# A change to a kernel

A Trainium2 kernel in Tile for eight cores. Each change is traced through the code before it is run; then its result is given, and at the end why.

## The inputs

From the reference program:

~~~python
kernel_name = 'mk_decoder_postln_d1_seqx_r4_7e9924'
~~~

The reference program's inputs, by name, type and shape, before any split over the cores:

~~~text
x: bfloat16 [4, 1024, 256]
ctx_1024: bfloat16 [4, 77, 256]
L0_attn_w_q: bfloat16 [256, 256]
L0_attn_w_k: bfloat16 [256, 256]
L0_attn_w_v: bfloat16 [256, 256]
L0_attn_w_o: bfloat16 [256, 256]
L0_xattn_Wq: bfloat16 [256, 256]
L0_xattn_bq: bfloat16 [256]
L0_xattn_Wk: bfloat16 [256, 256]
L0_xattn_bk: bfloat16 [256]
L0_xattn_Wv: bfloat16 [256, 256]
L0_xattn_bv: bfloat16 [256]
L0_ffn_gate_w: bfloat16 [256, 8]
L0_ffn_gate_b: bfloat16 [8]
L0_ffn_w1: bfloat16 [8, 256, 1024]
L0_ffn_b1: bfloat16 [8, 1024]
L0_ffn_w2: bfloat16 [8, 1024, 256]
L0_ffn_b2: bfloat16 [8, 256]
~~~

## The kernel

This version passes the check below. Lines that stand in the diff are not repeated here, as marked.

~~~python
import concourse.bass as bass
import concourse.tile as tile
from concourse import mybir
from concourse.masks import make_identity
F32 = mybir.dt.float32
F16 = mybir.dt.float16
BF = mybir.dt.bfloat16
I32 = mybir.dt.int32
ACT = mybir.ActivationFunctionType
ALU = mybir.AluOpType
AX = mybir.AxisListType
ET = mybir.EngineType
B8 = ("core_a", "core_b")
def input_shard_spec():
    return {"x": (B8, None, None), "ctx_1024": (B8, None, None)}
def kernel(tc, ins, outs):
    nc = tc.nc
    V, S, T, G = nc.vector, nc.scalar, nc.tensor, nc.gpsimd
    pid = nc.sync.partition_id()
    half = pid % 2
# ... lines 21 to 28 stand in the diff
    def ldw(key, nm, eng):
        raw[key] = sb([128, 2, 256], BF, "w_" + key)
        eng.dma_start(out=raw[key][:], in_=ins[nm][:, :].rearrange("(t p) d -> p t d", p=128))
    ldw("q", "L0_attn_w_q", nc.scalar)
    ldw("k", "L0_attn_w_k", nc.scalar)
    nc.sync.dma_start(out=xs[:, 0:4, :], in_=x[0, bass.ds(half * 512, 512), :].rearrange("(p t) d -> p t d", p=128))
    nc.sync.dma_start(out=xs[:, 4:8, :], in_=x[0, bass.ds(512 - half * 512, 512), :].rearrange("(p t) d -> p t d", p=128))
    ldw("v", "L0_attn_w_v", nc.sync)
    ldw("o", "L0_attn_w_o", nc.sync)
    ctx = sb([77, 256], BF, "ctx")
    nc.sync.dma_start(out=ctx[:], in_=ins["ctx_1024"][0])
    for nm in ("Wq", "Wk", "Wv"):
        ldw("c" + nm, "L0_xattn_" + nm, nc.sync)
    bq = sb([128, 2, 1], BF, "bq")
    bk = sb([128, 2, 1], BF, "bk")
    bv = sb([1, 256], BF, "bv")
    gw = sb([128, 2, 8], BF, "gw")
    gb = sb([1, 8], BF, "gb")
    b2 = sb([8, 256], BF, "b2")
    w1 = sb([128, 8, 2, 1024], BF, "w1")
    w2 = sb([128, 8, 8, 256], BF, "w2")
    b1z = sb([128, 1024], BF, "b1z")
    sel = sb([128, 8, 256], BF, "sel")
    with nc.allow_non_contiguous_dma(reason="small"):
        nc.sync.dma_start(out=bq[:], in_=ins["L0_xattn_bq"][:].rearrange("(t p o) -> p t o", p=128, o=1))
        nc.sync.dma_start(out=bk[:], in_=ins["L0_xattn_bk"][:].rearrange("(t p o) -> p t o", p=128, o=1))
    nc.sync.dma_start(out=bv[:], in_=ins["L0_xattn_bv"][:].rearrange("(o d) -> o d", o=1))
    nc.sync.dma_start(out=gw[:], in_=ins["L0_ffn_gate_w"][:, :].rearrange("(t p) e -> p t e", p=128))
    nc.sync.dma_start(out=gb[:], in_=ins["L0_ffn_gate_b"][:].rearrange("(o d) -> o d", o=1))
    nc.sync.dma_start(out=b2[:], in_=ins["L0_ffn_b2"][:, :])
    idb = sb([128, 128], BF, "idb")
    make_identity(nc, idb[:])
    KT = sb([128, 4, 1024], F16, "KT")
    Qz = sb([128, 4, 2, 512], F16, "Qz")
    VA = sb([128, 8, 16, 32], F16, "VA")
    G.memset(VA[:].rearrange("p a b c -> p (a b c)").bitcast(F32), 0.0)
    G.memset(VA[:, :, :, 16:17], 1.0)
    mk = sb([128, 2], F32, "mk")
    for a in range(2):
        for r in range(4):
            V.memset(mk[32 * r:32 * r + 32, a:a + 1], 1.0 if r % 2 == a else 0.0)
    wT = {}
    for nm in ("q", "k"):
        wT[nm] = sb([128, 2, 16, 32], BF, "wT_" + nm)
        V.memset(wT[nm][:].rearrange("p a b c -> p (a b c)").bitcast(F32), 0.0)
    for nm in ("v", "cWq"):
        wT[nm] = sb([128, 2, 256], BF, "wT_" + nm)
    wo = sb([128, 2, 16, 32], BF, "wo")
    woT = sb([128, 4, 256], BF, "woT")
    blk = sb([128, 128], F32, "blk")
    V.memset(blk[:], 0.0)
    for j in range(4):
        V.memset(blk[32 * j:32 * j + 32, 32 * j + 16:32 * j + 17], 1.0)
    ones = sb([1, 128], BF, "ones")
    V.memset(ones[:], 1.0)
    one16 = sb([128, 1], F32, "one16")
    V.tensor_reduce(one16[:], idb[:, 16:128:32], axis=AX.X, op=ALU.add)
    onesb = sb([128, 128], BF, "onesb")
    V.memset(onesb[:], 1.0)
    mhalf = sb([128, 2], F32, "mhalf")
# ... lines 89 to 95 stand in the diff
            q = p[:, dh, :, 0] if pro else ms([128, 4, 128], BF, "tpx")[:]
            for t in range(4):
                T.transpose(q[:, t, :], xs[:, 4 * c + t, dh * 128:(dh + 1) * 128], idb[:])
            o = xT[:, dh, c * 512:(c + 1) * 512].rearrange("p (t f) -> p t f", t=4)
            if dh == 0 or not pro:
                V.tensor_copy(o, q)
            else:
                S.activation(o, q, ACT.Copy)
    def wt(key):
        p = ms([128, 2, 2, 128], BF, "tpw")
        for dh in range(2):
            for ot in range(2):
                T.transpose(p[:, dh, ot, :], raw[key][:, ot, dh * 128:(dh + 1) * 128], idb[:])
        if key == "q":
            S.activation(wT[key][:, :, :, 0:16], p[:].rearrange("p a o (h d) -> p a (o h) d", d=16), ACT.Copy)
        elif key == "k":
            V.tensor_copy(wT[key][:, :, :, 0:16], p[:].rearrange("p a o (h d) -> p a (o h) d", d=16))
        else:
            V.tensor_copy(wT[key][:], p[:].rearrange("p a o d -> p a (o d)"))
    ksum = sb([128, 4], F32, "ksum")
    def wg(nm, g, dh):
        return wT[nm][:, dh, 4 * g:4 * g + 4, :].rearrange("p h d -> p (h d)")
    def proj_k(g, c, act=False):
        kp = ps.tile([128, 512], F32, name="kp", tag="avB", bufs=1) if act else ms([128, 512], F32, "kp")
        for dh in range(2):
            T.matmul(kp[:], lhsT=wg("k", g, dh), rhs=xT[:, dh, c * 512:(c + 1) * 512], start=dh == 0, stop=dh == 1)
        if c == 0:
            V.tensor_reduce(ksum[:, g:g + 1], kp[:, 0:256], axis=AX.X, op=ALU.add, apply_absolute_value=True)
        if act:
            S.activation(KT[:, g, c * 512:(c + 1) * 512], kp[:], ACT.Identity, bias=one16[:])
        else:
            V.tensor_scalar(KT[:, g, c * 512:(c + 1) * 512], kp[:], one16[:], None, op0=ALU.add)
    qps = {}
    def proj_q1(g, act=False):
        qp = ps.tile([128, 512], F32, name="qp", tag="avA", bufs=1) if act else ms([128, 512], F32, "qp")
        for dh in range(2):
            T.matmul(qp[:], lhsT=wg("q", g, dh), rhs=xT[:, dh, 0:512], start=dh == 0, stop=False, skip_group_check=True)
        aq = wk.tile([128, 512], F16, name="aq")
        if act:
            S.activation(aq[:], qp[:], ACT.Abs)
        else:
            V.tensor_copy(aq[:], qp[:])
            aqi = aq[:].bitcast(mybir.dt.uint16)
            V.tensor_single_scalar(aqi, aqi, 0x7FFF, op=ALU.bitwise_and)
        qps[g] = qp, aq
    def proj_q2(g, act=False):
        qp, aq = qps.pop(g)
        bl = wk.tile([128, 128], F16, name="bl")
        V.tensor_scalar(bl[:], blk[:], ksum[:, g:g + 1], -2.0 / 256.0, op0=ALU.mult, op1=ALU.mult)
        T.matmul(qp[:], lhsT=bl[:], rhs=aq[:], start=False, stop=True, skip_group_check=True)
        if act:
            for cs in (slice(0, 256), slice(256, 512)):
                V.tensor_scalar(Qz[:, g, 0, cs], qp[:, cs], mk[:, 0:1], None, op0=ALU.mult)
                S.activation(Qz[:, g, 1, cs], qp[:, cs], ACT.Copy, scale=mk[:, 1:2])
        else:
            qt = wk.tile([128, 512], F16, name="qt")
            V.tensor_copy(qt[:], qp[:])
            V.tensor_scalar(Qz[:, g, 0, :], qt[:], mk[:, 0:1], None, op0=ALU.mult)
            V.tensor_scalar(Qz[:, g, 1, :], qt[:], mk[:, 1:2], None, op0=ALU.mult)
    def proj_v(kt):
        vp = ms([128, 2, 256], F32, "vp")
        for k2 in range(2):
            for dh in range(2):
                T.matmul(vp[:, k2, :], lhsT=xT[:, dh, (kt + k2) * 128:(kt + k2 + 1) * 128], rhs=wT["v"][:, dh, :],
                         start=dh == 0, stop=dh == 1)
        V.tensor_copy(VA[:, kt:kt + 2, :, 0:16], vp[:].rearrange("p k (h d) -> p k h d", d=16))
    ctxT = sb([128, 2, 77], BF, "ctxT")
    bkf = sb([128, 2, 1], F32, "bkf")
    K2T = sb([128, 2, 77], F16, "K2T")
    V2 = sb([77, 256], F16, "V2")
    GT = sb([128, 2, 77], F16, "GT")
    gbr = sb([1, 77], F16, "gbr")
    idh = sb([128, 128], F16, "idh")
    iotaf = sb([128, 128], F32, "iotaf")
    iob = sb([128, 128], BF, "iob")
    pidx = sb([128, 1], F32, "pidx")
    triu = sb([128, 128], BF, "triu")
    yb = [sb([128, 2, 2, 128], BF, "yb%d" % i) for i in range(2)]
    def late_consts():
        V.tensor_copy(idh[:], idb[:])
        G.iota(iotaf[:], [[1, 128]], base=0, channel_multiplier=0, allow_small_or_imprecise_dtypes=True)
        G.iota(pidx[:], [[0, 1]], base=0, channel_multiplier=1, allow_small_or_imprecise_dtypes=True)
        G.tensor_copy(iob[:], iotaf[:])
        V.tensor_scalar(triu[:], iotaf[:], pidx[:], None, op0=ALU.is_gt)
        G.memset(b1z[:], 0.0)
        nc.sync.dma_start(out=b1z[0:8, :], in_=ins["L0_ffn_b1"][:, :])
        for i in range(2):
            G.memset(yb[i][:].rearrange("p a t s -> p (a t s)"), 0.0)
        G.tensor_copy(sel[:], idb[:, 0:8].unsqueeze(2).broadcast_to([128, 8, 256]))
        G.tensor_copy(bkf[:], bk[:])
    def out_weights():
        G.memset(wo[:].rearrange("p a b c -> p (a b c)").bitcast(F32), 0.0)
        G.tensor_copy(wo[:, :, :, 0:16], raw["o"][:].rearrange("p t (h d) -> p t h d", d=16))
        yield
        for ot in range(2):
            p = ms([128, 4, 128], BF, "tpo")
            for g in range(4):
                T.transpose(p[:, g, :], wo[:, ot, 4 * g:4 * g + 4, :].rearrange("p h d -> p (h d)"), idb[:])
            V.tensor_copy(woT[:, :, ot * 128:(ot + 1) * 128], p[:])
            yield
    def context():
        wt("cWq")
        p = ms([128, 2, 128], BF, "tpc")
        for dh in range(2):
            T.transpose(p[:, dh, 0:77], ctx[:, dh * 128:(dh + 1) * 128], idb[:77, :77])
        V.tensor_copy(ctxT[:], p[:, :, 0:77])
        yield
        p = ms([128, 2, 77], F32, "k2p")
        for oh in range(2):
            for dh in range(2):
                T.matmul(p[:, oh, :], lhsT=raw["cWk"][:, dh, oh * 128:(oh + 1) * 128], rhs=ctxT[:, dh, :],
                         start=dh == 0, stop=dh == 1)
        for oh in range(2):
            V.tensor_scalar(K2T[:, oh, :], p[:, oh, :], bkf[:, oh, :], None, op0=ALU.add)
        yield
        p = ms([77, 256], F32, "v2p")
        for dh in range(2):
            T.matmul(p[:], lhsT=ctxT[:, dh, :], rhs=raw["cWv"][:, dh, :], start=dh == 0, stop=False)
        T.matmul(p[:], lhsT=ones[:, :77], rhs=bv[:], start=False, stop=True)
        V.tensor_copy(V2[:], p[:])
        yield
        p = ms([128, 2, 77], F32, "gp")
        for dh in range(2):
            for oh in range(2):
                T.matmul(p[:, dh, :], lhsT=wT["cWq"][:, oh, dh * 128:(dh + 1) * 128], rhs=K2T[:, oh, :],
                         start=oh == 0, stop=oh == 1)
        V.tensor_copy(GT[:], p[:])
        p = ms([1, 77], F32, "gbp")
        for oh in range(2):
# ... lines 225 to 232 stand in the diff
        def run_av(q):
            c, g, i, P = q
            q0, nq = CH[c]
            nk = 256 // nq
            if i == 0:
                cur["av"] = [ps.tile([128, nq], F32, name="av%d" % r, tag="av" + "AB"[r], bufs=1) for r in range(2)]
            av = cur["av"]
            for k in range(nk):
                kt = nk * i + k
                for j in range(4):
                    for r in range(2):
                        T.matmul(av[r][32 * j:32 * j + 32, :], lhsT=VA[64 * r:64 * r + 64, kt, 4 * g + j, :],
                                 rhs=P[64 * r:64 * r + 64, j // 2, k, j % 2, :], start=kt == 0, stop=kt == 7,
                                 skip_group_check=True, tile_position=(64 * r, 32 * j))
            if kt == 7:
                s = wk.tile([128, nq], F32, name="avs")
                V.tensor_copy(s[:], av[0][:])
# ... lines 250 to 258 stand in the diff
            for g in range(4):
                for i in range(8 // nk):
                    sc = ps.tile([128, 2, nk, 2, nq], F32, name="sc", tag="sc")
                    for k in range(nk):
                        kt = nk * i + k
                        for cc in range(4):
                            for r in range(2):
                                T.matmul(sc[32 * cc:32 * cc + 32, r, k],
                                         lhsT=KT[64 * r:64 * r + 64, g, kt * 128 + 32 * cc:kt * 128 + 32 * cc + 32],
                                         rhs=Qz[64 * r:64 * r + 64, g, :, q0:q0 + nq], start=True, stop=True,
                                         skip_group_check=True, tile_position=(64 * r, 32 * cc))
# ... lines 270 to 368 stand in the diff
        cnt = wk.tile([1, 8], F32, name="cnt")
# ... lines 370 to 438 stand in the diff
                else:
                    V.tensor_copy(o, i)
# ... lines 441 to 589 stand in the diff
                                           repeat="R p f -> S p R f")
# ... lines 591 to 598 stand in the diff
        xt(0, True)
        proj_q1(0, True)
# ... lines 601 to 630 stand in the diff
~~~

## The check

Each version is built for the chip and then run in the instruction-level simulator with its race detector on. The run must end, and the outputs must be finite and agree with the reference within bounds. A version can fail by a data race, a semaphore race, a deadlock, NaN or inf, wrong values, a read of memory that it has not written, or a refusal by the build. The simulator fills memory that was never written with NaN and refuses most reads of bytes that still belong to an earlier tile. Tile gives a tile its slot at its first write; tiles of one tag take their slots in the order in which the code first writes them, while other ready work may be reordered; a deadlock over slots is found when the kernel is built.

## Change 1, to the kernel above

~~~diff
--- before.py
+++ after.py
@@ -21,8 +21,8 @@
     cst = tc.alloc_tile_pool(name="cst", bufs=1)
     wk = tc.alloc_tile_pool(name="wk", bufs=2)
     ps = tc.alloc_tile_pool(name="ps", bufs=2, space=bass.MemoryType.PSUM)
-    def sb(shape, dt, name):
-        return cst.tile(shape, dt, name=name)
+    def sb(shape, dt, name, tag=None):
+        return cst.tile(shape, dt, name=name, tag=tag or name)
     x = ins["x"]
     xs = sb([128, 8, 256], BF, "xs")
     raw = {}
@@ -89,7 +89,7 @@
     V.memset(mhalf[:], -0.5)
     def ms(shape, dt, name):
         return ps.tile(shape, dt, name=name, tag="ms")
-    xT = sb([128, 2, 1024], BF, "xT")
+    xT = sb([128, 2, 1024], BF, "xT", "early")
     def xt(c, pro=False):
         p = ps.tile([128, 2, 4, 2, 128], BF, name="tpx", tag="sc") if pro else None
         for dh in range(2):
@@ -225,8 +225,9 @@
             T.matmul(p[:], lhsT=bq[:, oh, :], rhs=K2T[:, oh, :], start=oh == 0, stop=oh == 1)
         V.tensor_copy(gbr[:], p[:])
         yield
-    CH = [(0, 256), (256, 256)]
+    CH = [(0, 256), (256, 128), (384, 128)]
     AO = sb([128, 4, 512], F16, "AO")
+    RL = sb([128, 4, 16], F32, "RL")
     def attention():
         pend = []
         cur = {}
@@ -250,9 +251,9 @@
                 V.tensor_tensor(s[:], s[:], av[1][:], op=ALU.add)
                 lb = wk.tile([128, nq], F32, name="avl")
                 V.transpose(lb[:], s[:])
-                rr = wk.tile([128, nq // 32, 1], F32, name="rr")
-                V.reciprocal(rr[:, :, 0], lb[:, 16::32])
-                V.transpose(lb[:], rr[:].broadcast_to([128, nq // 32, 32]))
+                rr = RL[:, g, q0 // 32:(q0 + nq) // 32]
+                V.reciprocal(rr, lb[:, 16::32])
+                V.transpose(lb[:], rr.unsqueeze(2).broadcast_to([128, nq // 32, 32]))
                 G.tensor_tensor(AO[:, g, q0:q0 + nq], s[:], lb[:], op=ALU.mult)
         for c, (q0, nq) in enumerate(CH):
             nk = 256 // nq
@@ -270,99 +271,103 @@
                     P = wk.tile([128, 2, nk, 2, nq], BF, name="P", bufs=3)
                     S.activation(P[:], sc[:], ACT.Exp, scale=0.25)
                     pend.append((c, g, i, P))
+                    ended = None
                     if len(pend) > 2:
-                        run_av(pend.pop(0))
-                    yield
-        while pend:
-            run_av(pend.pop(0))
-        yield
-    x2s = [sb([128, 2, 256], F16, "x2s%d" % c) for c in range(2)]
-    res = [sb([128, 2, 256], BF, "res%d" % c) for c in range(2)]
-    def norm(y3, nm, dst):
-        mv = wk.tile([128, 2, 2], F32, name="mv" + nm)
-        for t in range(2):
+                        q = pend.pop(0)
+                        run_av(q)
+                        if q[1] == 3 and (q[2] + 1) * (256 // CH[q[0]][1]) == 8:
+                            ended = q[0]
+                    yield ended
+        for q in pend:
+            run_av(q)
+        yield len(CH) - 1
+    x2s = [sb([128, n // 128, 256], F16, "x2s%d" % c) for c, (_, n) in enumerate(CH)]
+    res = [sb([128, n // 128, 256], BF, "res%d" % c) for c, (_, n) in enumerate(CH)]
+    def norm(nt, y3, nm, dst):
+        mv = wk.tile([128, nt, 2], F32, name="mv" + nm)
+        for t in range(nt):
             st = wk.tile([128, 6], F32, name="st" + nm)
             V.bn_stats(st[:], y3[:, t, :])
             V.bn_aggr(mv[:, t, :], st[:])
-        ve = wk.tile([128, 2], F32, name="ve" + nm)
+        ve = wk.tile([128, nt], F32, name="ve" + nm)
         V.tensor_scalar_add(ve[:], mv[:, :, 1], 1e-5)
-        rs = wk.tile([128, 2], F32, name="rs" + nm)
-        G.tensor_tensor(rs[:], ve[:], mhalf[:], op=ALU.pow)
-        for t in range(2):
+        rs = wk.tile([128, nt], F32, name="rs" + nm)
+        G.tensor_tensor(rs[:], ve[:], mhalf[:, 0:nt], op=ALU.pow)
+        for t in range(nt):
             V.tensor_scalar(dst[:, t, :], y3[:, t, :], mv[:, t, 0:1], rs[:, t:t + 1], op0=ALU.subtract, op1=ALU.mult)
-    def transp(src, dst):
-        p = ms([128, 2, 2, 128], F16, "tpa")
-        for dh in range(2):
-            for t in range(2):
+    def transp(nt, src, dst):
+        p = ms([128, 2, nt, 128], F16, "tpa")
+        for dh in range(2):
+            for t in range(nt):
                 T.transpose(p[:, dh, t, :], src[:, t, dh * 128:(dh + 1) * 128], idh[:])
         V.tensor_copy(dst[:], p[:].rearrange("p a t f -> p a (t f)"))
     st = {}
     def chain(c):
-        cs = slice(2 * c, 2 * c + 2)
-        p = ms([128, 2, 256], F32, "op")
-        q0 = CH[c][0]
-        for t in range(2):
+        q0, nq = CH[c]
+        nt = nq // 128
+        t0 = q0 // 128
+        k = 0.55 + 0.225 * nt
+        p = ms([128, nt, 256], F32, "op")
+        for t in range(nt):
             for g in range(4):
                 T.matmul(p[:, t, :], lhsT=AO[:, g, q0 + t * 128:q0 + (t + 1) * 128], rhs=woT[:, g, :],
                          start=g == 0, stop=g == 3)
-        y = wk.tile([128, 2, 256], F32, name="y", tag="y", bufs=1)
-        V.tensor_tensor(y[:], p[:], xs[:, cs, :], op=ALU.add)
-        x1h = wk.tile([128, 2, 256], F16, name="x1h")
-        norm(y, "1", x1h)
-        yield
-        yield
-        x1T = wk.tile([128, 2, 256], F16, name="x1T")
-        transp(x1h, x1T)
-        yield
-        sp = ms([128, 2, 77], F32, "sp")
-        for t in range(2):
+        y = wk.tile([128, nt, 256], F32, name="y", tag="y", bufs=1)
+        V.tensor_tensor(y[:], p[:], xs[:, t0:t0 + nt, :], op=ALU.add)
+        x1h = wk.tile([128, nt, 256], F16, name="x1h")
+        norm(nt, y, "1", x1h)
+        yield 0.25 * nt, 4.3 * k
+        x1T = wk.tile([128, 2, nq], F16, name="x1T")
+        transp(nt, x1h, x1T)
+        yield 0.15 * nt, 0.9
+        sp = ms([128, nt, 77], F32, "sp")
+        for t in range(nt):
             for dh in range(2):
                 T.matmul(sp[:, t, :], lhsT=x1T[:, dh, t * 128:(t + 1) * 128], rhs=GT[:, dh, :], start=dh == 0, stop=False)
             T.matmul(sp[:, t, :], lhsT=ones[:], rhs=gbr[:], start=False, stop=True)
-        mx = wk.tile([128, 2], F32, name="mx")
+        mx = wk.tile([128, nt], F32, name="mx")
         V.tensor_reduce(mx[:], sp[:], axis=AX.X, op=ALU.max)
-        nm = wk.tile([128, 2], F32, name="nm")
+        nm = wk.tile([128, nt], F32, name="nm")
         V.tensor_scalar_mul(nm[:], mx[:], -1.0 / 16.0)
-        A = wk.tile([128, 2, 77], F16, name="A")
-        sm = wk.tile([128, 2], F32, name="sm")
-        for t in range(2):
+        A = wk.tile([128, nt, 77], F16, name="A")
+        sm = wk.tile([128, nt], F32, name="sm")
+        for t in range(nt):
             S.activation(A[:, t, :], sp[:, t, :], ACT.Exp, bias=nm[:, t:t + 1], scale=1.0 / 16.0, accum_out=sm[:, t:t + 1])
-        rc = wk.tile([128, 2], F32, name="rc")
+        rc = wk.tile([128, nt], F32, name="rc")
         V.reciprocal(rc[:], sm[:])
-        yield
-        p = ms([77, 2, 128], F16, "tA")
-        for t in range(2):
+        yield 0.13 * nt, 1.4 if fast[0] else 2.0
+        p = ms([77, nt, 128], F16, "tA")
+        for t in range(nt):
             T.transpose(p[:, t, :], A[:, t, :], idh[:])
-        AT = wk.tile([77, 2, 128], F16, name="AT")
+        AT = wk.tile([77, nt, 128], F16, name="AT")
         V.tensor_copy(AT[:], p[:])
-        yield
-        p = ms([128, 2, 256], F32, "xp")
-        for t in range(2):
+        yield 0.07 * nt, 0.8
+        p = ms([128, nt, 256], F32, "xp")
+        for t in range(nt):
             T.matmul(p[:, t, :], lhsT=AT[:, t, :], rhs=V2[:], start=True, stop=True)
-        y2 = wk.tile([128, 2, 256], F32, name="y2", tag="y", bufs=1)
-        for t in range(2):
+        y2 = wk.tile([128, nt, 256], F32, name="y2", tag="y", bufs=1)
+        for t in range(nt):
             V.scalar_tensor_tensor(y2[:, t, :], p[:, t, :], rc[:, t:t + 1], x1h[:, t, :], op0=ALU.mult, op1=ALU.add)
         x2h = x2s[c]
-        norm(y2, "2", x2h)
-        yield
-        yield
-        x2T = wk.tile([128, 2, 256], F16, name="x2T")
-        transp(x2h, x2T)
-        yield
-        lp = ms([128, 2, 8], F32, "lp")
-        for t in range(2):
+        norm(nt, y2, "2", x2h)
+        yield 0.13 * nt, 4.3 * k
+        x2T = wk.tile([128, 2, nq], F16, name="x2T")
+        transp(nt, x2h, x2T)
+        yield 0.15 * nt, 0.9
+        lp = ms([128, nt, 8], F32, "lp")
+        for t in range(nt):
             for dh in range(2):
                 T.matmul(lp[:, t, :], lhsT=x2T[:, dh, t * 128:(t + 1) * 128], rhs=gw[:, dh, :], start=dh == 0, stop=False)
             T.matmul(lp[:, t, :], lhsT=ones[:], rhs=gb[:], start=False, stop=True)
-        lg = wk.tile([128, 2, 8], F32, name="lg")
+        lg = wk.tile([128, nt, 8], F32, name="lg")
         V.tensor_copy(lg[:], lp[:])
-        m8 = wk.tile([128, 2, 8], F32, name="m8")
-        for t in range(2):
+        m8 = wk.tile([128, nt, 8], F32, name="m8")
+        for t in range(nt):
             V.max(m8[:, t, :], lg[:, t, :])
-        mask = wk.tile([128, 2, 8], BF, name="mask")
-        V.tensor_tensor(mask[:], lg[:], m8[:, :, 1:2].broadcast_to([128, 2, 8]), op=ALU.is_ge)
-        yield
-        pc = ms([128, 2, 2, 8], F32, "pc")
+        mask = wk.tile([128, nt, 8], BF, name="mask")
+        V.tensor_tensor(mask[:], lg[:], m8[:, :, 1:2].broadcast_to([128, nt, 8]), op=ALU.is_ge)
+        yield 0.12 * nt, 1.1
+        pc = ms([128, 2, nt, 8], F32, "pc")
         mf = mask[:].rearrange("p t e -> p (t e)")
         T.matmul(pc[:, 0].rearrange("p t e -> p (t e)"), lhsT=triu[:], rhs=mf, start=True, stop=True)
         T.matmul(pc[:, 1].rearrange("p t e -> p (t e)"), lhsT=onesb[:], rhs=mf, start=True, stop=True)
@@ -370,69 +375,64 @@
         V.tensor_reduce(cnt[:], pc[0:1, 1].rearrange("p t e -> p e t"), axis=AX.X, op=ALU.max)
         cnti = wk.tile([1, 8], I32, name="cnti")
         V.tensor_single_scalar(cnti[:], cnt[:], 1.0, op=ALU.max)
-        pos = wk.tile([128, 2, 8], F32, name="pos")
+        pos = wk.tile([128, nt, 8], F32, name="pos")
         V.scalar_tensor_tensor(pos[:], pc[:, 0], 1.0, mask[:], op0=ALU.add, op1=ALU.mult)
         V.tensor_scalar_add(pos[:], pos[:], -1.0)
-        OH = wk.tile([128, 2, 8, 128], BF, name="OH", bufs=1)
-        for e in range(2):
-            for t in range(2):
+        OH = wk.tile([128, nt, 8, 128], BF, name="OH", tag="OH%d" % nt, bufs=3 - nt)
+        for e in range(8):
+            for t in range(nt):
                 V.tensor_scalar(OH[:, t, e, :], iob[:], pos[:, t, e:e + 1], None, op0=ALU.is_equal)
-        lm = wk.tile([128, 2, 8], F32, name="lm")
-        V.tensor_tensor(lm[:], lg[:], m8[:, :, 0:1].broadcast_to([128, 2, 8]), op=ALU.subtract)
-        ex = wk.tile([128, 2, 8], F32, name="ex")
+        lm = wk.tile([128, nt, 8], F32, name="lm")
+        V.tensor_tensor(lm[:], lg[:], m8[:, :, 0:1].broadcast_to([128, nt, 8]), op=ALU.subtract)
+        ex = wk.tile([128, nt, 8], F32, name="ex")
         S.activation(ex[:], lm[:], ACT.Exp)
-        em = wk.tile([128, 2, 8], F32, name="em")
-        V.tensor_tensor(em[:], ex[:], mask[:], op=ALU.mult)
-        es = wk.tile([128, 2], F32, name="es")
-        V.tensor_reduce(es[:], em[:], axis=AX.X, op=ALU.add)
-        er = wk.tile([128, 2, 1], F32, name="er")
-        V.reciprocal(er[:, :, 0], es[:])
-        TW = wk.tile([128, 2, 8, 2], BF, name="TW")
-        V.tensor_tensor(TW[:, :, :, 1], em[:], er[:].broadcast_to([128, 2, 8]), op=ALU.mult)
-        G.tensor_copy(TW[:, :, :, 0], pidx[:].unsqueeze(2).broadcast_to([128, 2, 8]))
-        for e in range(2, 8):
-            for t in range(2):
-                V.tensor_scalar(OH[:, t, e, :], iob[:], pos[:, t, e:e + 1], None, op0=ALU.is_equal)
-        C8 = wk.tile([128, 2, 8], BF, name="C8")
-        V.tensor_copy(C8[:], TW[:, :, :, 1])
-        st[c] = OH, TW, cnti, C8
-        yield
+        st[c] = OH, cnti, mask, ex
+        yield 0.07, 0.5 + 1.3 * nt
     fast = [False]
     ysb = sb([128, 8, 2, 256], BF, "ysb")
     def moe(c):
-        OH, TW, cnti, C8 = st.pop(c)
+        OH, cnti, mask, ex = st.pop(c)
+        nt = CH[c][1] // 128
+        per = 4 // nt
         _, regs = nc.values_load_multi_w_load_instructions(
             cnti[0:1, 0:8], engines=(ET.PE, ET.DVE, ET.Activation), min_val=1, max_val=128,
             skip_runtime_bounds_check_because="counts of 128 tokens clamped to at least 1")
-        base = 16 * c
-        def shapes(eng, spec):
+        def shapes(eng, mults):
             one = eng.to_reg(1)
-            cs_ = {k: eng.to_reg(k) for k in sorted({m for _, m in spec} - {1} | {128})}
+            consts = {k: eng.to_reg(k) for k in sorted({m for m in mults if m > 1} | {128})}
+            spec = [(regs[e], m) for e in range(8) for m in mults]
             handles = []
             for q in range(0, len(spec), 4):
                 part = spec[q:q + 4]
-                rg = [eng.shape_register(base + q + i) for i in range(len(part))]
-                eng.move_shape(rg, [[(one, n), (cs_[128], cs_[m]) if m > 1 else (one, one), (one, one), (one, one)]
+                rg = [eng.shape_register(16 * (c % 2) + q + i) for i in range(len(part))]
+                eng.move_shape(rg, [[(one, n), (consts[128], consts[m]) if m > 1 else (one, one), (one, one), (one, one)]
                                     for n, m in part])
                 handles += rg
-            return handles
-        hT = shapes(T, [(regs[e], m) for e in range(8) for m in (2, 1)])
-        hV = shapes(V, [(regs[e], m) for e in range(8) for m in (4, 8)])
-        hS = shapes(S, [(regs[e], m) for e in range(8) for m in (4, 8)])
-        tw = ms([128, 2, 8, 2], F32, "twp")
-        for t in range(2):
-            for e in range(8):
-                T.matmul(tw[:, t, e, :], lhsT=OH[:, t, e, :], rhs=TW[:, t, e, :], start=True, stop=True)
-        tws = wk.tile([128, 2, 8, 2], F32, name="tws")
-        V.tensor_copy(tws[:], tw[:])
-        CT = wk.tile([128, 2, 8, 128], BF, name="CT", bufs=1)
-        xgs, hh, yts, acc = {}, {}, {}, []
-        def ev(e, on_act, out, in_, relu=False, wide=0):
+            return {(e, m): handles[len(mults) * e + i] for e in range(8) for i, m in enumerate(mults)}
+        hT = shapes(T, sorted({1, nt}))
+        hV = shapes(V, [2 * nt, 8] if nt == 2 or fast[0] else [2, 4])
+        hS = shapes(S, [2 * nt, 8]) if nt == 2 or fast[0] else None
+        em = wk.tile([128, nt, 8], F32, name="em")
+        V.tensor_tensor(em[:], ex[:], mask[:], op=ALU.mult)
+        es = wk.tile([128, nt], F32, name="es")
+        V.tensor_reduce(es[:], em[:], axis=AX.X, op=ALU.add)
+        er = wk.tile([128, nt, 1], F32, name="er")
+        V.reciprocal(er[:, :, 0], es[:])
+        TW = wk.tile([128, nt, 8, 2], BF, name="TW")
+        V.tensor_tensor(TW[:, :, :, 1], em[:], er[:].broadcast_to([128, nt, 8]), op=ALU.mult)
+        G.tensor_copy(TW[:, :, :, 0], pidx[:].unsqueeze(2).broadcast_to([128, nt, 8]))
+        C8 = wk.tile([128, nt, 8], BF, name="C8")
+        V.tensor_copy(C8[:], TW[:, :, :, 1])
+        tws = wk.tile([128, nt, 8, 2], F32, name="tws")
+        CT = wk.tile([128, nt, 8, 128], BF, name="CT", bufs=1)
+        c8s = wk.tile([8, nt, 128], BF, name="c8s")
+        xgs, hh, yts, acc, todo = {}, {}, {}, [], []
+        def ev(e, on_act, m, out, in_, relu=False):
             if on_act and fast[0]:
-                r = hS[2 * e + wide]
+                r = hS[e, m]
                 S.activation(out.shape_from_register(r), in_.shape_from_register(r), ACT.Relu if relu else ACT.Copy)
             else:
-                r = hV[2 * e + wide]
+                r = hV[e, m]
                 o, i = out.shape_from_register(r), in_.shape_from_register(r)
                 if relu:
                     V.tensor_scalar(o, i, 0.0, None, op0=ALU.max)
@@ -441,149 +441,163 @@
         def flat(a):
             return a.rearrange("p a t s -> p (a t) s")
         def gather(e):
-            xg = ms([128, 2, 2, 128], F32, "xg")
-            r1 = hT[2 * e + 1]
+            xg = ms([128, 2, nt, 128], F32, "xg")
+            r1 = hT[e, 1]
             for dh in range(2):
-                for t in range(2):
+                for t in range(nt):
                     T.matmul(xg[:, dh, t, :].shape_from_register(r1), lhsT=x2s[c][:, t, dh * 128:(dh + 1) * 128],
                              rhs=OH[:, t, e, :].shape_from_register(r1), start=True, stop=True)
-            xgs[e] = wk.tile([128, 2, 2, 128], BF, name="xgs")
-            ev(e, False, flat(xgs[e][:]), flat(xg[:]))
-        def up(e, part):
-            if part == 0:
-                hh[e] = wk.tile([128, 8, 2, 128], BF, name="h")
-            r2 = hT[2 * e]
-            wide = fast[0]
-            if wide:
-                hw = ps.tile([128, 4, 2, 128], F32, name="hw", tag="sc")
-            for f in range(4):
-                fc = 4 * part + f
-                if wide:
-                    hp = hw[:, f]
-                else:
-                    if f % 2 == 0:
-                        hw = ms([128, 2, 2, 128], F32, "hp")
-                    hp = hw[:, f % 2]
+            xgs[e] = wk.tile([128, 2, nt, 128], BF, name="xgs")
+            ev(e, False, 2 * nt, flat(xgs[e][:]), flat(xg[:]))
+        def up_bank(e, hw, f0, n):
+            r2 = hT[e, nt]
+            for f in range(n):
+                fc = f0 + f
                 for dh in range(2):
-                    T.matmul(hp.shape_from_register(r2), lhsT=w1[:, e, dh, fc * 128:(fc + 1) * 128],
-                             rhs=xgs[e][:, dh].shape_from_register(r2), start=dh == 0, stop=False)
-                T.matmul(hp.shape_from_register(r2), lhsT=b1z[:, fc * 128:(fc + 1) * 128],
-                         rhs=sel[:, e].rearrange("p (t s) -> p t s", t=2).shape_from_register(r2), start=False, stop=True)
-                if not wide and f % 2 == 1:
-                    ev(e, False, flat(hh[e][:, fc - 1:fc + 1]), flat(hw[:]), True)
-            if wide:
-                ev(e, part == 1, flat(hh[e][:, 4 * part:4 * part + 4]), flat(hw[:]), True, 1)
+                    T.matmul(hw[:, f].shape_from_register(r2) if nt == 2 else hw[:, f, 0].shape_from_register(r2),
+                             lhsT=w1[:, e, dh, fc * 128:(fc + 1) * 128],
+                             rhs=(xgs[e][:, dh] if nt == 2 else xgs[e][:, dh, 0]).shape_from_register(r2),
+                             start=dh == 0, stop=False)
+                se = sel[:, e, 0:nt * 128].rearrange("p (t s) -> p t s", t=nt)
+                T.matmul(hw[:, f].shape_from_register(r2) if nt == 2 else hw[:, f, 0].shape_from_register(r2),
+                         lhsT=b1z[:, fc * 128:(fc + 1) * 128],
+                         rhs=(se if nt == 2 else se[:, 0]).shape_from_register(r2), start=False, stop=True)
+        def up(e):
+            hh[e] = wk.tile([128, 8, nt, 128], BF, name="h")
+            if fast[0]:
+                n = 2 * per
+                for i in range(8 // n):
+                    hw = ps.tile([128, n, nt, 128], F32, name="hw", tag="sc")
+                    up_bank(e, hw, n * i, n)
+                    ev(e, (e + i) % 2 == 1 if nt == 1 else i == 1, 8, flat(hh[e][:, n * i:n * i + n]), flat(hw[:]), True)
+                    yield
+            else:
+                for i in range(8 // per):
+                    hw = ms([128, per, nt, 128], F32, "hp")
+                    up_bank(e, hw, per * i, per)
+                    ev(e, False, 4, flat(hh[e][:, per * i:per * i + per]), flat(hw[:]), True)
+                    if i % 2 == 1:
+                        yield
         def down(e):
-            r2 = hT[2 * e]
-            yT = ms([128, 2, 2, 128], F32, "yT")
+            r2 = hT[e, nt]
+            yT = ms([128, 2, nt, 128], F32, "yT")
             for q in range(2):
                 for dh in range(2):
                     for fc in range(4 * q, 4 * q + 4):
-                        T.matmul(yT[:, dh].shape_from_register(r2), lhsT=w2[:, e, fc, dh * 128:(dh + 1) * 128],
-                                 rhs=hh[e][:, fc].shape_from_register(r2), start=q == 0 and dh == 0 and fc == 0,
-                                 stop=q == 1 and fc == 7, skip_group_check=True)
+                        T.matmul((yT[:, dh] if nt == 2 else yT[:, dh, 0]).shape_from_register(r2),
+                                 lhsT=w2[:, e, fc, dh * 128:(dh + 1) * 128],
+                                 rhs=(hh[e][:, fc] if nt == 2 else hh[e][:, fc, 0]).shape_from_register(r2),
+                                 start=q == 0 and dh == 0 and fc == 0, stop=q == 1 and fc == 7, skip_group_check=True)
             yts[e] = yb[e % 2]
-            ev(e, True, flat(yts[e][:]), flat(yT[:]))
-            for t in range(2):
-                V.tensor_scalar(CT[:, t, e, :], iob[:], tws[:, t, e, 0:1], tws[:, t, e, 1:2], op0=ALU.is_equal, op1=ALU.mult)
+            ev(e, True, 2 * nt, flat(yts[e][:, :, 0:nt]), flat(yT[:]))
+        def weights(e):
+            for t in range(nt):
+                G.tensor_scalar(CT[:, t, e, :], iob[:], tws[:, t, e, 0:1], tws[:, t, e, 1:2], op0=ALU.is_equal, op1=ALU.mult)
         def turn(e):
-            yp = (ps.tile([128, 2, 256], BF, name="yp", tag="avB", bufs=1) if fast[0] else ms([128, 2, 256], BF, "yp"))
-            for t in range(2):
+            yp = (ps.tile([128, nt, 256], BF, name="yp", tag="avB", bufs=1) if fast[0] else ms([128, nt, 256], BF, "yp"))
+            for t in range(nt):
                 for dh in range(2):
                     T.transpose(yp[:, t, dh * 128:(dh + 1) * 128], yts[e][:, dh, t, :], idb[:])
             if fast[0]:
-                S.activation(ysb[:, e], yp[:], ACT.Copy)
+                S.activation(ysb[:, e, 0:nt], yp[:], ACT.Copy)
             else:
-                V.tensor_copy(ysb[:, e], yp[:])
-        todo = []
-        def scatter():
-            if not fast[0]:
-                return
+                V.tensor_copy(ysb[:, e, 0:nt], yp[:])
+            todo.append(e)
+        def scatter(limit):
             if not acc:
-                p = ms([8, 2, 128], BF, "c8t")
-                for t in range(2):
-                    T.transpose(p[:, t, :], C8[:, t, :], idb[:])
-                c8s = wk.tile([8, 2, 128], BF, name="c8s")
-                V.tensor_copy(c8s[:], p[:])
-                acc.append(ps.tile([128, 2, 256], F32, name="acc", tag="avA", bufs=1))
-                for t in range(2):
+                acc.append(ps.tile([128, nt, 256], F32, name="acc", tag="avA", bufs=1) if fast[0]
+                           else ms([128, nt, 256], F32, "acc"))
+                for t in range(nt):
                     T.matmul(acc[0][:, t, :], lhsT=c8s[:, t, :], rhs=b2[:], start=t == 0, stop=False, skip_group_check=True)
-            while todo:
+            for _ in range(min(limit, len(todo))):
                 e = todo.pop(0)
-                for t in range(2):
+                for t in range(nt):
                     T.matmul(acc[0][:, t, :], lhsT=CT[:, t, e, :], rhs=ysb[:, e, t, :], start=False, stop=True,
                              skip_group_check=True)
         gather(0)
-        yield
+        yield 0.1, 0.5
+        tw = ms([128, nt, 8, 2], F32, "twp")
+        for t in range(nt):
+            for e in range(8):
+                T.matmul(tw[:, t, e, :], lhsT=OH[:, t, e, :], rhs=TW[:, t, e, :], start=True, stop=True)
+        V.tensor_copy(tws[:], tw[:])
+        p = ms([8, nt, 128], BF, "c8t")
+        for t in range(nt):
+            T.transpose(p[:, t, :], C8[:, t, :], idb[:])
+        V.tensor_copy(c8s[:], p[:])
+        yield 0.25 * nt, 0.3
+        u = 0.3 + 0.12 * nt
         for e in range(8):
-            up(e, 0)
-            if e > 0:
-                turn(e - 1)
-            yield
-            up(e, 1)
-            if e > 0:
-                todo.append(e - 1)
-                scatter()
+            for i, _ in enumerate(up(e)):
+                if i == 0:
+                    if e > 0:
+                        turn(e - 1)
+                    weights(e)
+                    if nt == 2:
+                        yield u, 0.1
             if e < 7:
                 gather(e + 1)
-            yield
+            if fast[0] and e > 0:
+                scatter(8)
+            yield u, 0.2
             down(e)
-            yield
+            yield u, 0.2
         turn(7)
-        todo.append(7)
-        scatter()
-        y3 = wk.tile([128, 2, 256], F32, name="y3", tag="y", bufs=1)
+        while todo:
+            yield 0.3, 0.3
+            scatter(2)
+        y3 = wk.tile([128, nt, 256], F32, name="y3", tag="y", bufs=1)
         V.tensor_tensor(y3[:], acc[0][:], x2s[c][:], op=ALU.add)
-        norm(y3, "3", res[c])
-        yield
-    def run(g):
-        for _ in g:
-            pass
+        norm(nt, y3, "3", res[c])
+        share(c)
     def load_moe():
         for e in range(8):
             nc.sync.dma_start(out=w1[:, e], in_=ins["L0_ffn_w1"][e].rearrange("(t p) f -> p t f", p=128))
             nc.sync.dma_start(out=w2[:, e], in_=ins["L0_ffn_w2"][e].rearrange("(t p) d -> p t d", p=128))
     def side_a():
         proj_v(0)
-        yield
+        yield 0.3, 0.9
         xt(1)
-        yield
+        yield 0.3, 0.9
         proj_k(0, 1)
-        yield
+        yield 0.3, 0.9
         proj_v(2)
-        yield
+        yield 0.3, 0.9
         proj_q1(1)
-        yield
+        yield 0.3, 0.9
         proj_v(4)
-        yield
+        yield 0.3, 0.9
         proj_k(1, 0)
-        yield
+        yield 0.3, 0.9
         proj_q2(1)
         proj_v(6)
-        yield
+        yield 0.3, 0.9
         late_consts()
-        yield
+        yield 0.0, 0.9
         proj_k(1, 1)
-        yield
+        yield 0.3, 0.9
         ow = out_weights()
         for g in (2, 3):
             proj_q1(g)
-            yield
+            yield 0.3, 0.9
             proj_k(g, 0)
-            yield
+            yield 0.3, 0.9
             proj_q2(g)
-            yield
+            yield 0.3, 0.9
             proj_k(g, 1)
-            yield
-            yield
+            yield 0.3, 1.9
             next(ow, None)
             next(ow, None)
-            yield
-        yield from ow
-        yield from context()
-    load_moe()
-    every = [sb([128, 8, 512], BF, "every%d" % c) for c in range(2)]
+            yield 0.3, 1.0
+        for _ in ow:
+            yield 0.3, 0.9
+        for _ in context():
+            yield 0.3, 0.9
+    every = {}
     def share(c):
+        nt = CH[c][1] // 128
+        t0 = CH[c][0] // 128
+        every[c] = sb([128, 8, nt * 256], BF, "every%d" % c, "early" if c == 1 else None)
         with tc.collective(replica_groups=[list(range(8))], shared_outs=[every[c][:]], sems=1) as cc:
             (recv,) = cc.sems
             cc.remote_dma_broadcast_einops(every[c][:], res[c][:].rearrange("p t d -> p (t d)"), remote_sem=recv,
@@ -591,8 +605,9 @@
             cc.wait_inc(recv, 16, acquire=[every[c][:]])
         of = outs[0][:, :, :].rearrange("b (h p t) d -> p (b h) t d", p=128, h=2)
         for r in range(0, 8, 4):
-            nc.sync.dma_start(out=of[:, r:r + 4, 2 * c:2 * c + 2, :],
-                              in_=every[c][:, r:r + 4, :].rearrange("p r (t d) -> p r t d", t=2))
+            nc.sync.dma_start(out=of[:, r:r + 4, t0:t0 + nt, :],
+                              in_=every[c][:, r:r + 4, :].rearrange("p r (t d) -> p r t d", t=nt))
+    load_moe()
     with tc.manual_schedule(engines={ET.PE, ET.Activation, ET.DVE}):
         wt("q")
         wt("k")
@@ -601,30 +616,48 @@
         proj_k(0, 0, True)
         wt("v")
         proj_q2(0, True)
-        att = attention()
-        a, b = side_a(), None
-        for step in range(65):
-            next(att)
-            if step < 34:
-                next(a, None)
-            elif step < 50:
-                if b is None:
-                    run(a)
-                    b = chain(0)
-                next(b, None)
+        now = [0.0]
+        live = []
+        def start(key, gen, lag=0.0):
+            live.append([key, gen, now[0] + lag])
+            live.sort(key=lambda s: s[0])
+        def eligible():
+            moes = [s for s in live if s[0][0] == 2][:1]
+            return [s for s in live if s[0][0] != 2] + moes
+        def step():
+            for s in eligible():
+                if s[2] <= now[0]:
+                    got = next(s[1], None)
+                    if got is None:
+                        live.remove(s)
+                        if s[0][0] == 1:
+                            start((2, s[0][1]), moe(s[0][1]))
+                        return 0.0
+                    s[2] = now[0] + got[0] + got[1]
+                    return got[0]
+            return None
+        start((0, 0), side_a())
+        for ended in attention():
+            if ended is not None:
+                start((1, ended), chain(ended), 2.6 if ended < 2 else 1.5)
+            used = 0.0
+            for _ in range(3):
+                got = step()
+                if got is None:
+                    break
+                used += got
+                if got > 0.0:
+                    break
+            now[0] += max(0.96, 0.42 + (0.19 if used else 0.0) + used)
+        fast[0] = True
+        for _ in range(1000):
+            if not live:
+                break
+            used = step()
+            if used is None:
+                now[0] = max(now[0], min(s[2] for s in eligible()))
             else:
-                if step == 50:
-                    run(b)
-                    b = moe(0)
-                next(b)
-        fast[0] = True
-        a = chain(1)
-        while True:
-            x1_, x2_ = next(a, "end"), next(b, "end")
-            if x1_ == "end" and x2_ == "end":
-                break
-        share(0)
-        run(moe(1))
-        share(1)
+                now[0] += used
+        assert not live
     for p_ in (ps, wk, cst):
         p_.release()
~~~

### Trace

1. Hunks in the diff's order.
   - `sb` gains a `tag`, and `xT` takes the tag `early` (4096 B per partition).
   - `CH` becomes (0,256), (256,128), (384,128); `RL` replaces `rr`.
   - `attention` yields `ended`.
   - `x2s`, `res`, `norm`, `transp` and `chain` take `nt`; chain yields become (cost, lag) pairs; `OH` gets the tags `OH1` and `OH2`.
   - `moe` keys its shape handles by (e, m), moves the `em`/`TW`/`C8` work into itself, builds `CT` on GpSimd, and calls `share`.
   - `side_a` yields pairs.
   - `every[c]` is created inside `share`, and `every[1]` takes tag `early`.
   - The fixed count (`if step < 34: next(a, None)`) is replaced by a clock: `now`, `live`, `step`.

2. PSUM shapes of the new chunks. For nq=128, nk=2, `sc` is 2·2·2·128·4 = 4096 B, two banks. Index r picks the bank and k a half of it, so the two row tiles stay in different banks, as the Trainium skill's PSUM page demands. A second `start=True` in a bank clears bits, not data, by the same page. For `av`, kt = 2i+k runs 0..7 and ends at i=3, k=1, so `if kt == 7` fires once per g. `hw` with nt=1 is 8·128·4 = 4096 B, with each f inside one bank. This place holds.

3. `ended`. For c=0, `(7 + 1) * 1 == 8`; for c=1, `(3 + 1) * 2 == 8`. Units 31 and 47 are popped at attention steps 33 and 49, counting from 0. The last two units are flushed and the final yield gives 2. Every chunk's chain starts once.

4. Shape handles. nt=2 on PE: mults [1,2], handle 2e+i, 16 registers from 0. nt=1: 8 registers from 16 for c=1 and from 0 for c=2. `hS` is None only for nt=1 while `fast[0]` is false. Could moe(1) begin then? `eligible` admits only the first moe, and chain(1)'s lags alone are about 15 after a start lag of 2.6, against about 15 attention steps left. No early start is evident. Reuse of register 0 by c=2 follows moe(0)'s instructions in each engine's program; the Trainium skill does not say more.

5. `early`. `every[1]` needs 8·256·2 = 4096 B, equal to `xT`. The readers of `xT` are `proj_k`, `proj_q1`, `proj_v`. `shared_outs=[every[c][:]]` names the destination to the collective, which has ready signals for its peers. Whether `xT`'s readers are all issued before depends on the clock, traced next.

6. The clock, by hand. `start((0, 0), side_a())` sets its due time to 0. Each attention iteration first runs the generator to its yield, so unit k's QK matmuls, its Exp and, once `len(pend) > 2`, one `run_av` are emitted before the side step. After a side step, `s[2] = now[0] + got[0] + got[1]`, so `yield 0.3, 0.9` makes the next due time now + 1.2. Then `now[0] += max(0.96, 0.42 + (0.19 if used else 0.0) + used)` = max(0.96, 0.91) = 0.96.
   - Step 0: now 0, `proj_v(0)` runs, due 1.2.
   - Step 1: now 0.96 < 1.2, `step` returns None, now becomes 1.92.
   - Step 2: `xt(1)` runs, due 3.12.
   - Step 3: now 2.88 < 3.12, nothing.
   - Step 4: now 3.84, `proj_k(0, 1)` runs, due 5.04.
   - Step 6: `proj_v(2)`.

   Side work therefore advances on every second attention step; the old loop advanced it on each one through `if step < 34: next(a, None)`. `for _ in range(3)` does not catch up, since it breaks at the first positive cost.

7. Does attention meet its producers at this rate? Unit 4 is g=0, i=4, kt=4, with `lhsT=KT[64 * r:64 * r + 64, g, kt * 128 + 32 * cc:...]`, columns 512 to 639 of `KT[:, 0]`. Who writes them? The prologue has `proj_k(0, 0, True)`, columns 0 to 511 only. Columns 512 to 1023 come from `proj_k(0, 1)`, the third side step. Under the old count that ran after unit 2's emission; under the clock it runs after unit 4's. At attention step 4 the QK matmul is emitted before the writer exists in the program.

8. Could anything else have written those bytes, or delay the read? `KT` has no memset; only `Qz`'s zeros come through `mk` and `VA`'s through `G.memset`. `KT` is its own tag in `cst`, with no earlier owner. Dependency tracking orders a read after writes already traced; a later write is ordered behind the read as a WAR. With PE, ACT and DVE under `manual_schedule`, issue follows the written order. So the matmul reads never-written fp16 of `KT`, NaN in the simulator, on every schedule.

9. Later places, briefly. `run_av` of unit 2 (kt=2) is emitted at step 4, while `proj_v(2)` runs at step 6, so it would use zeroed V and still-one denominators. g=1 begins at step 8 but `proj_q2(1)` is side step 7, run at step 14, so `Qz[:, 1]` is unwritten as well. `chain(0)`, started at step 33, would meet `woT` and `GT` before their writers.

10. Weighing. The read of `KT[:, 0, 512:640]` at unit 4 comes first and is independent of timing. The stale `VA` use comes after unit 4's scores in the same attention step, and the `Qz` and chain reads later still. No slot cycle or engine rule comes before it. The forecast is a failure by reading memory before anything writes it; the visible sign may be NaN in the scores.

Verdict before the run: it reads memory that it has not written, or goes out of bounds (chance of passing: 6 in 100).

### Result

The version read memory that it had not written, or went out of bounds.

~~~text
concourse.bass_interp.WorkerFailure: Worker process crashed during simulation: 1 (exit code 1), 2 (exit code 1), 3 (exit code 1), 4 (exit code 1), 5 (exit code 1), 6 (exit code 1), 7 (exit code 1), 8 (exit code 1)
Worker 1 raised RuntimeError: Attempt to read data for sbuf tensor KT_145 (id: 26) accessed memory that's uninitialized
(The other workers' errors are in this exception's `raised`, and on stderr.)
~~~

## Trying a fix

Steps 6 and 7 found the fault: workers 1 to 8 crash, and worker 1's uninitialized `KT_145` is the tile that unit 4 reads before `proj_k(0, 1)`. Side work needs one turn per 0.96 step. Separately, `yb` steps 256 while the shape register likely holds 128.

~~~diff
--- before.py
+++ after.py
@@ -489,6 +489,7 @@
                                  rhs=(hh[e][:, fc] if nt == 2 else hh[e][:, fc, 0]).shape_from_register(r2),
                                  start=q == 0 and dh == 0 and fc == 0, stop=q == 1 and fc == 7, skip_group_check=True)
-            yts[e] = yb[e % 2]
-            ev(e, True, 2 * nt, flat(yts[e][:, :, 0:nt]), flat(yT[:]))
+            yall = yb[e % 2][:].rearrange("p a t s -> p (a t s)")
+            yts[e] = yall[:, 0:2 * nt * 128].rearrange("p (a t s) -> p a t s", a=2, t=nt)
+            ev(e, True, 2 * nt, flat(yts[e]), flat(yT[:]))
         def weights(e):
             for t in range(nt):
@@ -634,5 +635,5 @@
                             start((2, s[0][1]), moe(s[0][1]))
                         return 0.0
-                    s[2] = now[0] + got[0] + got[1]
+                    s[2] = now[0] + got[1] + (got[0] if s[0][0] else 0.0)
                     return got[0]
             return None
~~~

A lag of 0.9 fits inside 0.96, so `proj_k(0, 1)` follows step 2, `proj_v(6)` step 7 and `proj_k(3, 1)` step 20; `context` ends before step 33. Every producer then precedes its reader. The `yb` view packs both halves 128 apart for either `nt`. Remaining risks, which the first crash hid, are the shared `early` slot under remote writes and three collectives; these keep the estimate moderate. Chance of passing: 71 in 100.

The patched version passed the check.

The pass confirms that the pacing change and the `yb` view work together in the check; the patched version was not run on a chip. The due-time line cures the early reads by putting the writers first, giving up the side work's cost in its spacing. `move_shape` is given 128 beside each `m` above 1; that this replaces the 256 between the halves of `yb` is inferred, and no run tested the `yb` hunk alone. The sentence on the view is not exact: for `nt` of 2 the two halves lie 256 apart, and it is the blocks of the flattened `(a t)` axis that lie 128 apart for either `nt`. `hS` being None for `nt` of 1 before `fast[0]` still rests on timing.

## Why change 1 failed

The deciding rule is that, in straight code without a manual dependency, the writes that Tile orders a read behind are those traced before it, whether or not `manual_schedule` is used: there, emission order must put a producer before its reader, and a write traced later does not order an earlier read. Before the change, `next(a, None)` on every step below 34 protected these lines. The cure still rests on the clock's constants. A chip would be harmed too: the matmul would take whatever bytes lay in `KT`.

The trace in hindsight. The forecast was right. Steps 6 and 7 decided it, and their counts up to the failing read are right. Step 6's "every second attention step" is too broad for what follows: after `late_consts`, whose cost is 0.0, the next side step comes one step later, and after `yield 0.3, 1.9` three steps later. Step 4 is off: "chain(1)'s lags alone are about 15"; they sum to 14.165, and only with the costs, 1.07, reach 15.235. Step 8 took the read to return NaN, and step 10 thought NaN in the scores a possible visible sign; the simulator instead refused the read as uninitialized. Step 9's other late producers are real in the failing order, though its run stopped before them; the patched version puts `proj_v(2)` at step 3 and `proj_q2(1)` at step 7, before their readers. It keeps the `early` tag of step 5 and the register reuse of step 4, and both passed the check there.

To carry over. When a fixed one-per-step interleave becomes a due-time clock, compare cost plus lag with the clock's smallest increment, and trace each producer's step against its first reader.
